# A change to a kernel

A Trainium2 kernel in raw Bass for eight cores. Each change is traced through the code before it is run; then its result is given, and at the end why.

## The inputs

The reference program's inputs, by name, type and shape, before any split over the cores:

~~~text
L0_attn_hidden_states: float32 [2, 1024, 256]
L0_attn_Wq: float32 [256, 256]
L0_attn_Wk: float32 [256, 64]
L0_attn_Wv: float32 [256, 64]
L0_attn_Wo: float32 [256, 256]
L0_ffn_w1: float32 [704, 256]
L0_ffn_w2: float32 [704, 256]
L0_ffn_w3: float32 [256, 704]
L1_attn_wq: float32 [2048, 256]
L1_attn_wk: float32 [512, 256]
L1_attn_wv: float32 [512, 256]
L1_attn_wo: float32 [256, 2048]
L1_ffn_w1: float32 [1024, 256]
L1_ffn_b1: float32 [1024]
L1_ffn_w2: float32 [256, 1024]
L1_ffn_b2: float32 [256]
~~~

## The kernel

This version passes the check below. Parts that the changes do not touch are left out, as marked.

~~~python
from contextlib import ExitStack
import numpy as np
import concourse.bass as bass
from concourse import mybir
F32 = mybir.dt.float32
F16 = mybir.dt.float16
U32 = mybir.dt.uint32
ALU = mybir.AluOpType
ACT = mybir.ActivationFunctionType
AX = mybir.AxisListType
CORES = 8
P = 128
B, S, DM = 2, 1024, 256
CPR = CORES // B
# ... lines 15 to 19 left out
NT = len(ROWS)
ORDER = (0, 2, 1)
NOWN = OWN // P
GROUPS = ((0, WIN + P), (WIN + P, SO))
# ... lines 24 to 26 left out
NK = S // P
KC = DM // P
# ... lines 29 to 35 left out
GQC = [G0 * (b - a) for a, b in GROUPS]
MT = [(g, j, i) for g in range(NG) for j in range(KV0) for i in range(GQC[g] // P)]
NH = GQC[0] // P
GJ = [(g, j) for g in range(NG) for j in range(KV0)]
NST = len(GJ) * NK
QTILES = -(-SO // P)
TW = 4 * D0
F0 = 704
FC0 = [P] * (F0 // P) + [F0 % P]
# ... lines 45 to 48 left out
NQB = P // QB
# ... lines 50 to 54 left out
F1 = 1024
NF1 = F1 // P
U_PIECES = 8
# ... lines 58 to 60 left out
def build(nc, x_in, cos0, sin0, cos1, sin1, ident, pick, mask, wqkv0, wo0, w1, w2, w3,
          wq1, wk1, wv1, wo1, f1w1, f1b1, f1w2, f1b2, out):
    ctx = ExitStack()
    with ctx:
        def sb(name, shape, dt=F32):
            return ctx.enter_context(nc.sbuf_tensor(name, shape, dt))
        def sem(name):
            return ctx.enter_context(nc.semaphore(name))
        psum = ctx.enter_context(nc.psum_tensor("psum", [P, 8, BANK], F32))
        def bank(i):
            return psum[:, i, :]
        def bank16(i):
            return psum[:, i, :].bitcast(F16)
        def shared(name, words):
            area = sb(name, [P, words])
            def part():
                at = [0]
                def cut(cols, dt=F32):
                    n = cols if dt == F32 else cols // 2
                    a = area[:, at[0]:at[0] + n]
                    at[0] += n
                    assert at[0] <= words, (name, at[0], words)
                    return a if dt == F32 else a.bitcast(dt)
                return cut
            return part
        id32 = sb("id32", [P, P])
        id16 = sb("id16", [P, P], F16)
        pick_s = sb("pick_s", [P, P])
        mask16 = sb("mask16", [P, 2, LQ], F16)
        c0 = sb("c0", [P, NK, 8])
        s0 = sb("s0", [P, NK, 8])
        c1 = sb("c1", [P, NT, 32])
        s1 = sb("s1", [P, NT, 2, 32])
        wqkv0_s = sb("wqkv0_s", [P, KC, QKV0])
        wo0_s = sb("wo0_s", [P, KV0, DM])
        wq1_s = sb("wq1_s", [P, KC, H1 * D1])
        wk1_s = sb("wk1_s", [P, KC, NR])
        wv1_s = sb("wv1_s", [P, KC, NR])
        wo1_s = sb("wo1_s", [P, H1 * D1 // P, DM])
        t1 = sb("t1", [P, KC, F0], F16)
        t2 = sb("t2", [P, KC, F0], F16)
        t3 = sb("t3", [P, NF0, DM], F16)
        u1 = sb("u1", [P, KC, F1], F16)
        u2 = sb("u2", [P, NF1, DM], F16)
        b1c = sb("b1c", [P, NF1])
# ... lines 106 to 113 stand in the diff
        xqhi = sb("xqhi", [P, KC, SO], F16)
        xqlo = sb("xqlo", [P, KC, SO], F16)
        halves0 = sb("halves0", [P, KC, 2, NR], F16)
        stats = sb("stats", [P, NLN, 6])
        mv = sb("mv", [P, NLN, 2])
        rstd = sb("rstd", [P, NLN])
        mhalf = sb("mhalf", [P, 2])
        xhi = sb("xhi", [P, KC, SO], F16)
        xlo = sb("xlo", [P, KC, SO], F16)
        KT1 = sb("KT1", [P, GP1, SO])
        area0 = shared("area0", 3 * NK * DM)
        cut = area0()
        xk = cut(NK * DM).rearrange("p (t d) -> p t d", t=NK)
        xkn = cut(NK * DM).rearrange("p (t d) -> p t d", t=NK)
        xkT = cut(KC * S).rearrange("p (k s) -> p k s", k=KC)
        cut = area0()
        Vb = cut(NOWN * NQB * GP1 * P).rearrange("p (b g d) -> p b g d", b=NOWN * NQB, g=GP1)
        NFR = 4
        gate = cut(NFR * GN).rearrange("p (r n) -> p r n", r=NFR)
        hhi = cut(8 * SO, F16).rearrange("p (f n) -> p f n", f=8)
        area1 = shared("area1", 7936)
        cut = area1()
        QTf = cut(H0 * SO, F16)
        QT = [QTf[:, H0 * a:H0 * b].rearrange("p (h s) -> p h s", h=H0) for a, b in GROUPS]
        KT = cut(KV0 * S, F16).rearrange("p (h s) -> p h s", h=KV0)
        V0 = cut(NK * KV0 * QD).rearrange("p (t g d) -> p t g d", t=NK, g=KV0)
        PR = 4
# ... lines 141 to 163 left out
        mneg = sb("mneg", [P, len(MT) + 2 * NH], F16)
        warm = sb("warm", [P, BANK], F16)
        vals = sb("vals", [P, NT, NR])
        less16 = sb("less16", [P, 2 * KC * F1 // U_PIECES], F16)
        area2 = shared("area2", 2 * KC * F0 + NF0 * DM + 2 * KC * F1)
        cut = area2()
        raw1 = cut(KC * F0)
        raw2 = cut(KC * F0)
        raw3 = cut(NF0 * DM)
        raw4 = cut(KC * F1)
        raw5 = cut(NF1 * DM)
        cut = area2()
        rA = cut(2 * NR).rearrange("p (r n) -> p r n", r=2)
        rB = cut(2 * NR).rearrange("p (r n) -> p r n", r=2)
        rot = cut(2 * NR).rearrange("p (r n) -> p r n", r=2)
        QT1 = cut(2 * G1 * P).rearrange("p (r c s) -> p r c s", r=2, c=G1)
        xk_loaded = [sem(f"xk_loaded{i}") for i in range(4)]
        ident_loaded = sem("ident_loaded")
        loaded = sem("loaded")
        rawt_loaded = sem("rawt_loaded")
        rawu_loaded = sem("rawu_loaded")
        x_loaded = sem("x_loaded")
        wo0_zeroed = sem("wo0_zeroed")
        wo0_loaded = sem("wo0_loaded")
        l1_loaded = sem("l1_loaded")
        wo1_loaded = sem("wo1_loaded")
        x_stored = sem("x_stored")
# ... lines 191 to 197 stand in the diff
        warm_zeroed = sem("warm_zeroed")
        q_zeroed = sem("q_zeroed")
        k_filled = sem("k_filled")
        prep = sem("prep")
        vb_zeroed = sem("vb_zeroed")
        stat_done = sem("stat_done")
        var_ready = sem("var_ready")
        eps_added = sem("eps_added")
        rstd_ready = sem("rstd_ready")
        xn_ready = sem("xn_ready")
        xn_moved = sem("xn_moved")
        xT_ready = sem("xT_ready")
        qkv_ready = sem("qkv_ready")
        v0_out = sem("v0_out")
        rope_mul = sem("rope_mul")
        rope_done = sem("rope_done")
        hi_done = sem("hi_done")
        lo_done = sem("lo_done")
        qa_ready = sem("qa_ready")
        qb_ready = sem("qb_ready")
        kT_ready = sem("kT_ready")
        qa_moved = sem("qa_moved")
        qb_moved = sem("qb_moved")
        kT_moved = sem("kT_moved")
        half_ready = sem("half_ready")
        half_done = sem("half_done")
        comb_done = sem("comb_done")
        max_ready = sem("max_ready")
        max_done = sem("max_done")
        mrow_ready = sem("mrow_ready")
        mrow_moved = sem("mrow_moved")
# ... lines 229 to 231 left out
        osum_done = sem("osum_done")
# ... lines 233 to 277 left out
        MM = pe.matmul
        LN_ORDER = [(0, t) for t in range(NK)] + [(1, 0), (1, 2), (2, 0), (2, 2), (1, 1), (2, 1), (3, 0), (3, 1)]
        def ln_index(use, t):
            return LN_ORDER.index((use, t))
        def ln_stats(e, use, t):
            i = ln_index(use, t)
            rows = P if use == 0 else ROWS[t]
            src = xk[:, t, :] if use == 0 else x[0:rows, t, :]
            dve.bn_stats(stats[0:rows, i, :], src).then_inc(stat_done, 1)
            e.wait_ge(stat_done, i + 1)
            dve.bn_aggr(mv[0:rows, i, :], stats[0:rows, i, :]).then_inc(var_ready, 1)
        def ln_pow(e, use, t, n=1):
            i = ln_index(use, t)
            rows = P if use == 0 else ROWS[t]
            r = rstd[0:rows, i:i + n]
            e.wait_ge(var_ready, i + n)
            pool.tensor_scalar(r, mv[0:rows, i:i + n, 1], EPS, None, ALU.add).then_inc(eps_added, n)
            e.wait_ge(eps_added, i + n)
            pool.tensor_tensor(r, r, mhalf[0:rows, 0:n], ALU.pow).then_inc(rstd_ready, n)
        def ln_norm(e, use, t):
            i = ln_index(use, t)
            rows = P if use == 0 else ROWS[t]
            e.wait_ge(rstd_ready, i + 1)
            if use >= 2:
                e.wait_ge(xn_moved, ln_index(use - 1, t) + 1)
            src, dst = (xk[:, t, :], xkn[:, t, :]) if use == 0 else (x[0:rows, t, :], xn[0:rows, t, :])
            dve.tensor_scalar(dst, src, mv[0:rows, i, 0:1], rstd[0:rows, i:i + 1], ALU.subtract, ALU.mult).then_inc(xn_ready, 1)
        def ln_turn(e, use, t, dst):
            rows = P if use == 0 else ROWS[t]
            src = xkn[:, t, :] if use == 0 else xn[0:rows, t, :]
            e.wait_ge(xn_ready, ln_index(use, t) + 1)
# ... lines 309 to 315 stand in the diff
            "max max row max max max max out row max max max ").split()
        LATE_SLOTS = (
            "row out max max max out max row max max max out max row out out ").split()
        SINGLE = {("row", 0): 6, ("row", 5): 4, ("out", 3): 0, ("out", 4): 4, ("row", 6): 3, ("out", 5): 3, ("row", 7): 0,
                  ("out", 6): 1, ("out", 7): 6}
        slots = []
        pair = 0
        counts = {"half": 0, "max": NH, "row": 0, "out": 0}
        for kind in EARLY_SLOTS + LATE_SLOTS:
            late = len(slots) >= len(EARLY_SLOTS)
            if (kind, counts[kind]) in SINGLE:
                b = SINGLE[kind, counts[kind]]
            else:
                b = 0 if late else pair
                pair = 2 - pair
            slots.append((kind, counts[kind], b))
            counts[kind] += 1
        def max_tiles(r):
            return [m for m in range(len(MT)) if MT[m][0:2] == GJ[r]]
        nth = [[s[0] for s in slots[:n + 1]].count(kind) for n, (kind, _, _) in enumerate(slots)]
        def emptied(n):
            kind = slots[n][0]
            signal = {"half": half_done, "max": max_done, "row": mrow_moved, "out": o_done}[kind]
            return signal, nth[n] + (NH if kind == "half" else 0)
        def last_use(b, before):
            return max(n for n in range(before) if slots[n][2] == b)
        def half_bank(i):
            return 7 if i % 2 else 5
        def query_pieces(u):
            for g, (a, b) in enumerate(GROUPS):
# ... lines 346 to 348 left out
        def exp_count(step, part=0):
            return 2 * step + part if step < SB else 2 * SB + step - SB
        def score_bank(step, part=0):
            return 4 + (2 * step + part) % 3 if step < SB else 5 + (step - SB) % 2
        def group_size(step):
            a, b = GROUPS[GJ[step // NK][0]]
# ... lines 355 to 396 left out
        def normalise(e, engine, u):
            e.wait_ge(rc_done, u + 1)
            v = sE[:, u % 2, :].rearrange("p (m c) -> p m c", c=QB)
            engine.tensor_tensor(v, v, sboth[:, u % 2, :].unsqueeze(2).to_broadcast([P, NM, QB]), ALU.mult).then_inc(nrm_done, 1)
        V_ORDER = (0, 2, 1)
        VP = tuple((q, part, ev) for q in range(NQB) for part in range(2) for ev in range(2))
        def value_moves(i):
            t = V_ORDER[i]
            first = NQB * t if t < NOWN else -1
            return [(q, part, ev, first + q + part) for q, part, ev in VP
                    if q < ROWS[t] // QB and 0 <= first + q + part < NOWN * NQB]
# ... lines 408 to 430 left out
        def _(e):
# ... lines 432 to 437 left out
            loads(rawt_loaded,
                  (raw1.rearrange("p (k f) -> p k f", k=KC), w1.rearrange("(k p) f -> p k f", p=P)),
                  (raw2.rearrange("p (k f) -> p k f", k=KC), w2.rearrange("(k p) f -> p k f", p=P)),
                  (raw3.rearrange("p (k f) -> p k f", f=DM)[:, 0:5, :], w3[0:640, :].rearrange("(k p) f -> p k f", p=P)),
                  (raw3[0:64, 5 * DM:], w3[640:704, :]))
            loads(rawu_loaded,
                  (raw4.rearrange("p (k f) -> p k f", k=KC), f1w1.rearrange("(k p) f -> p k f", p=P)),
                  (raw5.rearrange("p (k f) -> p k f", f=DM), f1w2.rearrange("(k p) f -> p k f", p=P)))
# ... lines 446 to 451 left out
            loads(l1_loaded,
                  (mask16[:].rearrange("p a n -> p (a n)"), mask),
                  (c1[:].rearrange("p t c -> p (t c)"), cos1),
                  (s1[:].rearrange("p t a c -> p (t a c)"), sin1),
# ... lines 456 to 458 left out
            loads(wo1_loaded,
                  (wo1_s[:], wo1.rearrange("(k p) f -> p k f", p=P)),
                  (b1c[:], f1b1),
                  (b2r[:], f1b2.rearrange("(a n) -> a n", a=1).to_broadcast([P, DM])))
            for i in range(NT):
# ... lines 464 to 466 left out
                for q, part, ev, b in value_moves(i):
                    quad = QB * (2 * part + ev)
# ... lines 469 to 475 left out
        def _(e):
# ... lines 477 to 479 left out
            def half(m, second, b):
                MM(bank(b), queries(m), KT[:, MT[m][1], second * BANK:(second + 1) * BANK], start=True, stop=True).then_inc(half_ready, 1)
            e.wait_ge(warm_zeroed, 1)
            def keep_warm(n, b):
                for _ in range(n):
                    MM(bank(b), warm[:, 0:P], warm[:], start=True, stop=True)
# ... lines 486 to 491 left out
            def qkv0(u):
# ... lines 493 to 498 left out
                first = 0 if u < QTILES else H0 * D0
                for k in range(KC):
                    last = MM(bank(2 + u % 2)[:, first:QKV0], xkT[:, k, u * P:(u + 1) * P], wqkv0_s[:, k, first:],
                              start=(k == 0), stop=(k == KC - 1))
                last.then_inc(qkv_ready, 1)
            def turn_qk(u):
# ... lines 505 to 507 left out
                groups = ((4, 0, 8, qa_ready, qa_moved), (5, 8, 16, qb_ready, qb_moved), (6, 16, 20, kT_ready, kT_moved))
# ... lines 509 to 516 left out
            def first_half(i):
                if i == 0:
# ... lines 519 to 522 left out
                    e.wait_ge(kT_moved, NK // 2)
                if i >= 2:
                    e.wait_ge(half_done, i - 1)
                half(i, 0, half_bank(i))
            def slot(n):
                kind, which, b = slots[n]
                before = [] if kind == "row" and which == 0 else [m for m in range(n) if slots[m][2] == b or (b == 1 and slots[m][0:3:2] == ("max", 0))]
# ... lines 530 to 532 left out
                if (kind, which) == ("row", 5):
                    e.wait_ge(exp_done, exp_count(SB))
                if (kind, which) in (("row", 6), ("out", 5)):
                    e.wait_ge(lo2_done, 1)
                if n == 0:
                    e.wait_ge(kT_moved, NK)
                    e.wait_ge(rope_mul, NK)
                    e.wait_ge(v0_out, NK)
                if kind == "half":
                    half(which, 1, b)
                elif kind == "max":
                    kv = MT[which][1]
                    for part in range(2):
                        last = MM(bank(b + part), queries(which), KT[:, kv, part * BANK:(part + 1) * BANK], start=True, stop=True)
                    last.then_inc(max_ready, 1)
                elif kind == "row":
                    if which == 0:
                        e.wait_ge(comb_done, 1)
                    else:
                        e.wait_ge(max_done, max_tiles(which)[-1] + 1 - NH)
                    dst = psum[TW:TW + 1, b, :].bitcast(F16)
                    for i, m in enumerate(max_tiles(which)):
                        last = MM(dst[:, i * P:(i + 1) * P], mneg[:, m:m + 1], id16[:],
                                  start=True, stop=True, is_transpose=True, tile_position=(0, TW))
                    last.then_inc(mrow_ready, 1)
                else:
                    n = group_size(NK * which)
                    if which == 0:
# ... lines 561 to 568 stand in the diff
                used = [exp_count(n, i) for n in range(max(0, step - 2), step) for i in range(2 if n < SB else 1)
                        if score_bank(n, i) == score_bank(step, part)]
                if used:
                    e.wait_ge(exp_done, used[-1] + 1)
                first, heads = (G0 * j + 2 * part, 2) if g == 0 else (G0 * j, G0)
                q = QT[g][:, first:first + heads, :].rearrange("p h s -> p (h s)")
                MM(bank(score_bank(step, part))[:, 0:heads * group_size(step)], KT[:, j, kt * P:(kt + 1) * P], q,
                   start=True, stop=True).then_inc(st_ready, 1)
            def products(step):
                r, kt = divmod(step, NK)
                n = group_size(step)
                if kt == 0 and r >= 1:
                    e.wait_ge(osum_done, r)
                e.wait_ge(exp_done, exp_count(step + 1))
                for h in range(G0):
                    last = MM(psum[QD * h:QD * h + QD, 7, 0:n], V0[:, kt, GJ[r][1], :], prob0[:, step % PR, h * n:(h + 1) * n],
                              start=(kt == 0), stop=(kt == NK - 1), tile_position=(0, QD * h))
                last.then_inc(pv_done, 1)
            def out0(t, j):
                last = MM(bank(WO_BANK[t])[0:ROWS[t], 0:DM], on[:, j, COL0[t]:COL0[t] + ROWS[t]], wo0_s[:, j, :],
                          start=(j == 0), stop=(j == KV0 - 1))
                if j == KV0 - 1:
                    last.then_inc(wo_ready, 1)
            def turn0(g):
                a, b = GROUPS[g]
                dst = bank(TURN_BANK[g])[:, 0:KC * (b - a)].rearrange("p (k s) -> p k s", k=KC)
                for t in GTILES[g]:
                    ln_turn(e, 1, t, dst[:, :, COL0[t] - a:COL0[t] - a + ROWS[t]])
            def up0(g, f):
                a, b = GROUPS[g]
                n, size = up_index(0, g, f), FC0[f]
                if f == 0:
                    e.wait_ge(qstep, 3 * 4)
                    e.wait_ge(lo2_done, g + 1)
                    if g == 0:
                        e.wait_ge(o_done, KV0 + 1)
                if f >= 2:
                    e.wait_ge(hid_done, n - 1)
                o = bank(UP_BANKS[g][f % 2])[0:size, 0:2 * GN].rearrange("p (w s) -> p w s", w=2)
                for i, w in enumerate((t1, t2)):
                    for k in range(KC):
                        for part, xs in enumerate((xhi, xlo)):
                            last = MM(o[:, i, 0:b - a], w[:, k, f * P:f * P + size], xs[:, k, a:b],
                                      start=(k == 0 and part == 0), stop=(k == KC - 1 and part == 1))
                last.then_inc(up_ready, 1)
            def down0(t):
# ... lines 615 to 619 left out
                for f, size in enumerate(FC0):
                    e.wait_ge(hlo_done, up_index(0, g, f) + 1)
                    for part, hs in enumerate((hhi, hlo)):
                        last = MM(bank(DOWN_BANK[t])[0:ROWS[t], 0:DM], hs[0:size, f, COL0[t]:COL0[t] + ROWS[t]], t3[0:size, f, :],
                                  start=(f == 0 and part == 0), stop=(f == NF0 - 1 and part == 1))
# ... lines 625 to 631 left out
            def halves_product(o, t, piece):
# ... lines 633 to 636 left out
                for i, (xs, k, w) in enumerate(terms):
                    last = MM(o[0:rows, :], xs[:, k, cols], w[:, k, :], start=(i == 0), stop=(i == len(terms) - 1))
# ... lines 639 to 648 left out
            def attend(step):
                if step < 0:
# ... lines 651 to 653 left out
                else:
                    if step + 1 < NST:
                        scores0(step + 1, 0)
                    if step >= 1:
                        products(step - 1)
                    if step + 1 < SB:
                        scores0(step + 1, 1)
# ... lines 661 to 692 left out
            def scores(u):
# ... lines 694 to 703 left out
                MM(bank(o)[:, 0:LQ], id16[:], mask16[:, 1 if s == 0 else 0, :], start=True, stop=False, skip_group_check=True)
                for q in range(NQB):
                    for part in range(2):
                        k0 = (NQB * s + q + 1 - part) * QB
                        for ev in range(2):
                            quad = 32 * (2 * part + ev)
                            rows = slice(ev * D1, (ev + 1) * D1)
                            last = MM(psum[quad:quad + 32, o, q * P:(q + 1) * P], KT1[rows, gp, k0:k0 + QB],
                                      QT1[rows, u % 2, :, q * QB:(q + 1) * QB],
                                      start=False, stop=True, tile_position=(ev * D1, quad), skip_group_check=True)
                last.then_inc(sc_ready, 1)
            def outputs(u):
# ... lines 716 to 725 left out
                for q in range(NQB):
                    o = bank(6).rearrange("p (h s) -> p h s", h=G1)[:, :, q * QB:(q + 1) * QB]
                    last = MM(o, Vb[:, NQB * s + q, gp, :],
                              PT[:, u % 2, q * P:(q + 1) * P].rearrange("p (h s) -> p h s", h=G1), start=True, stop=True)
                last.then_inc(pv1_ready, 1)
            def out1(u):
# ... lines 732 to 738 left out
                for h in range(G1):
                    last = MM(bank(7)[:, s * DM:(s + 1) * DM], OT1[:, u % 2, h, :], wo1_s[:, G1 * gp + h, :],
# ... lines 741 to 746 left out
            def up1(t, f):
# ... lines 748 to 757 left out
                for k in range(KC):
                    for part, xs in enumerate((xhi, xlo)):
                        last = MM(bank(up1_bank(t, f))[:, 0:P], u1[:, k, f * P:(f + 1) * P], xs[:, k, a:b],
                                  start=(k == 0 and part == 0), stop=(k == KC - 1 and part == 1))
                last.then_inc(up_ready, 1)
            def down1(t):
                a, b = columns(1, t)
                e.wait_ge(sT_done, NU)
                for f in range(NF1):
                    e.wait_ge(hlo_done, up_index(1, t, f) + 1)
                    for part, hs in enumerate((hhi, hlo)):
                        last = MM(bank(4 + t)[:, 0:DM], hs[:, f, a:b], u2[:, f, :],
                                  start=(f == 0 and part == 0), stop=(f == NF1 - 1 and part == 1))
                last.then_inc(down_ready, 1)
            for n in range(3):
                turn_keys(n)
            qkv0(0)
            qkv0(1)
            turn_keys(3)
            turn_keys(4)
            qkv0(2)
            qkv0(3)
            turn_keys(5)
            for n in range(2):
                turn_qk(n)
                qkv0(n + 4)
            turn_keys(6)
            turn_keys(7)
            for n in range(2, 4):
                turn_qk(n)
                qkv0(n + 4)
            for n in range(2):
                turn_qk(n + 4)
                first_half(n)
            for n in range(2, 4):
                first_half(n)
                turn_qk(n + 4)
            first_half(4)
            keep_warm(2, 4)
            slot(0)
            slot(1)
            keep_warm(2, 4)
# ... lines 800 to 805 stand in the diff
            attend(1)
            for n in range(2, 4):
                attend(n)
                slot(n + 8)
            attend(4)
            for n in range(5, 11):
                attend(n)
                slot(n + 7)
            attend(11)
            for n in range(12, 19):
                attend(n)
                slot(n + 6)
            attend(19)
            for n in range(20, 23):
                attend(n)
                slot(n + 5)
            attend(23)
            for n in range(24, 29):
                attend(n)
                slot(n + 4)
            attend(29)
            for n in range(30, 33):
                attend(n)
                slot(n + 3)
            attend(33)
            attend(34)
            slot(36)
            slot(37)
# ... lines 834 to 957 left out
        def _(e):
            e.dma_start(id32[:], ident).then_inc(ident_loaded, 16)
            for dst, src in ((wqkv0_s[:], wqkv0.rearrange("(k p) f -> p k f", p=P)),
                             (c0[:].rearrange("p t c -> p (t c)"), cos0), (s0[:].rearrange("p t c -> p (t c)"), sin0)):
                e.dma_start(dst, src).then_inc(loaded, 16)
            sums = ((P, raw1), (P, raw2), (P, raw3[:, 0:5 * DM]), (64, raw3[0:64, 5 * DM:]), (P, raw4), (P, raw5))
            def weight_sum(n):
# ... lines 965 to 968 left out
                else:
                    e.wait_ge(absdone, n)
                sizes = work16[0:rows, 0:raw.shape[1]] if n < 4 else (u1, u2)[n - 4][:].rearrange("p k f -> p (k f)")
                act.activation(sizes, raw, ACT.Abs, accum_out=wabs[0:rows, n:n + 1]).then_inc(absdone, 1)
# ... lines 973 to 1005 left out
            def row(r):
                g, j = GJ[r]
                b = [s[2] for s in slots if s[0:2] == ("row", r)][0]
# ... lines 1009 to 1011 left out
            def output_sums(r):
                n = group_size(NK * r)
                e.wait_ge(pv_done, (r + 1) * NK)
                if r >= 1:
                    e.wait_ge(o_done, r)
                act.copy(osum[:, 0:n], bank(7)[:, 0:n]).then_inc(osum_done, 1)
            def exps0(step):
                g = GJ[step // NK][0]
                n = (2 if g == 0 else G0) * group_size(step)
                for part in range(2 - g):
                    e.wait_ge(st_ready, exp_count(step, part) + 1)
                    if step >= PR:
                        e.wait_ge(pv_done, step - PR + 1)
                    act.activation(prob0[:, step % PR, part * n:(part + 1) * n], bank(score_bank(step, part))[:, 0:n], ACT.Exp,
# ... lines 1026 to 1096 left out
            row(0)
            for n in range(7):
                exps0(n)
            row(1)
# ... lines 1101 to 1106 left out
            row(2)
# ... lines 1108 to 1113 left out
            row(3)
# ... lines 1115 to 1119 left out
            row(4)
# ... lines 1121 to 1127 left out
            row(5)
# ... lines 1129 to 1138 left out
            row(6)
# ... lines 1140 to 1152 left out
            row(7)
# ... lines 1154 to 1182 left out
            move_heads(6)
            move_values(2)
            move_heads(7)
            for n in range(1, 3):
                exps(n + 2)
                move_heads(n + 7)
                move_outputs(n)
            move_outputs(3)
            exps(5)
            exps(6)
            move_outputs(4)
            move_heads(10)
            move_outputs(5)
            split_high(e, 1, 0)
            exps(7)
            for n in range(2):
                move_outputs(n + 6)
                gelus(0, n)
            for n in range(2, 8):
                gelus(0, n)
            split_high(e, 1, 1)
            for n in range(8):
                gelus(1, n)
        @block.vector
        def _(e):
            def half_max(i, second, b):
                e.wait_ge(half_ready, NH * second + i + 1)
# ... lines 1210 to 1216 stand in the diff
            def rope0(u):
                if u == 0:
                    e.wait_ge(loaded, 16 * 3)
                e.wait_ge(v0_out, u + 1)
                if u >= QR:
                    e.wait_ge(hi_done, u - QR + 1)
                    e.wait_ge(lo_done, u - QR + 1)
                if u >= 1:
                    e.wait_ge(rope_done, u)
                h0 = 0 if u < QTILES else H0
                nh = HD0 - h0
                qk = bank(2 + u % 2)[:, h0 * D0:HD0 * D0].rearrange("p (h d) -> p h d", d=D0)[:, :, 0:8]
                pair = qk.rearrange("p h (i two) -> p h i two", two=2)
                rb = ropeB[:, h0:, :].rearrange("p h (i two) -> p h i two", two=2)
                sn = s0[:, u, :].rearrange("p (i two) -> p i two", two=2)
                dve.tensor_tensor(ropeA[:, h0:, :], qk, c0[:, u, :].unsqueeze(1).to_broadcast([P, nh, 8]), ALU.mult)
                for o in range(2):
                    last = dve.tensor_tensor(rb[:, :, :, o], pair[:, :, :, 1 - o],
                                             sn[:, :, o].unsqueeze(1).to_broadcast([P, nh, 4]), ALU.mult)
                last.then_inc(rope_mul, 1)
                e.wait_ge(rope_mul, u + 1)
                dve.tensor_tensor(qk32[:, u % QR, h0:, 0:8], ropeA[:, h0:, :], ropeB[:, h0:, :], ALU.add).then_inc(rope_done, 1)
            def move_qa(u):
                e.wait_ge(qa_ready, u + 1)
                for g, a, b, r in query_pieces(u):
                    last = dve.tensor_copy(QT[g][0:TW, 0:8, a:b],
                                           bank16(4)[0:TW, :].rearrange("p (h s) -> p h s", h=8)[:, :, r:r + b - a])
                last.then_inc(qa_moved, 1)
            def move_k(u):
                e.wait_ge(kT_ready, u + 1)
                dve.tensor_copy(KT[0:TW, :, u * P:(u + 1) * P],
                                bank16(6)[0:TW, 0:4 * P].rearrange("p (h s) -> p h s", h=4)).then_inc(kT_moved, 1)
            def first_half_max(i):
                half_max(i, 0, half_bank(i))
            def empty(n):
                kind, which, b = slots[n]
                if kind == "half":
                    half_max(which, 1, b)
                    if which == NH - 1:
                        e.wait_ge(half_done, 2 * NH)
                        first = len(MT)
                        dve.tensor_tensor(mneg[:, 0:NH], mneg[:, first:first + NH], mneg[:, first + NH:first + 2 * NH],
                                          ALU.min).then_inc(comb_done, 1)
                elif kind == "max":
                    e.wait_ge(max_ready, nth[n])
                    with nc.allow_low_precision(reason="a stabiliser: the same rounded value is in numerator and denominator"):
                        dve.tensor_reduce(mneg[:, which:which + 1], psum[:, b:b + 2, :], AX.XY, ALU.max,
                                          negate=True).then_inc(max_done, 1)
                elif kind == "out":
                    g, j = GJ[which]
                    first, end = GROUPS[g]
                    e.wait_ge(den_ready, which + 1)
                    if which >= 1:
                        e.wait_ge(o_done, which)
                    dve.reciprocal(orec[:, 0:end - first], bank(b)[:, 0:end - first]).then_inc(orec_done, 1)
                    e.wait_ge(orec_done, which + 1)
                    dve.tensor_tensor(on[:, j, first:end], osum[:, 0:end - first], orec[:, 0:end - first], ALU.mult).then_inc(o_done, 1)
            def residual(use, t, src, done):
                dve.tensor_tensor(x[0:ROWS[t], t, :], src, x[0:ROWS[t], t, :], ALU.add).then_inc(done, 1)
            def hidden(g, f):
# ... lines 1277 to 1281 left out
                dve.scalar_tensor_tensor(hid[0:size, n % NFR, 0:b - a], gate[0:size, n % NFR, 0:b - a], 1.0,
                                         bank(UP_BANKS[g][f % 2])[0:size, GN:GN + b - a], ALU.add, ALU.mult).then_inc(hid_done, 1)
            def after_down0(i):
# ... lines 1285 to 1287 left out
                dve.scalar_tensor_tensor(rows, bank(DOWN_BANK[t])[0:ROWS[t], 0:DM], 0.5, rows, ALU.mult, ALU.add).then_inc(xb_res, 1)
                e.wait_ge(xb_res, i + 1)
                ln_stats(e, 2, t)
            def after_out0(t):
# ... lines 1292 to 1294 left out
                residual(1, t, bank(WO_BANK[t])[0:ROWS[t], 0:DM], xa_res)
                e.wait_ge(xa_res, ORDER.index(t) + 1)
                ln_stats(e, 1, t)
            def rope(n):
# ... lines 1299 to 1306 left out
                dve.tensor_tensor(rA[0:rows, n % 2, :].rearrange("p (h c) -> p h c", c=32), ps.rearrange("p (h c) -> p h c", c=32),
                                  c1[0:rows, t, :].unsqueeze(1).to_broadcast([rows, 16, 32]), ALU.mult)
                half = ps.rearrange("p (h a c) -> p h a c", a=2, c=32)
                rb = rB[0:rows, n % 2, :].rearrange("p (h a c) -> p h a c", a=2, c=32)
                for a in range(2):
                    last = dve.tensor_tensor(rb[:, :, a, :], half[:, :, 1 - a, :],
                                             s1[0:rows, t, a, :].unsqueeze(1).to_broadcast([rows, 8, 32]), ALU.mult)
# ... lines 1314 to 1328 left out
                e.wait_ge(sT_done, u + 1)
                dve.tensor_reduce(smax[:, u % 2, :], sT[:, u % 2, :].rearrange("p (m c) -> p m c", c=QB), AX.X, ALU.max
                                  ).then_inc(mx_done, 1)
                e.wait_ge(mx_done, u + 1)
                both_parts(mboth, smax, u, ALU.max, mb_done)
            def denominators(u):
                e.wait_ge(ex_done, u + 1)
                if u >= 2:
                    e.wait_ge(nrm_done, u - 1)
                dve.tensor_reduce(ssum[:, u % 2, :], sE[:, u % 2, :].rearrange("p (m c) -> p m c", c=QB), AX.X, ALU.add
                                  ).then_inc(sm_done, 1)
                e.wait_ge(sm_done, u + 1)
                both_parts(sboth, ssum, u, ALU.add, sb_done)
                e.wait_ge(sb_done, u + 1)
                dve.reciprocal(sboth[:, u % 2, :], sboth[:, u % 2, :]).then_inc(rc_done, 1)
            def turn_back(u):
                e.wait_ge(nrm_done, u + 1)
                if u >= 2:
                    e.wait_ge(pv1_ready, u - 1)
                dve.transpose(PT[:, u % 2, :], sE[:, u % 2, :]).then_inc(pT_done, 1)
            def after_out1(t):
                e.wait_ge(op_done, GP1 * (t + 1))
                residual(3, t, bank(7)[:, t * DM:(t + 1) * DM], xc_res)
                e.wait_ge(xc_res, t + 1)
                ln_stats(e, 3, t)
            def ternary(n):
                w, part = divmod(n, U_PIECES // 2)
# ... lines 1356 to 1362 stand in the diff
                e.wait_ge(less_done, n + 1)
                dve.scalar_tensor_tensor((u1, u2)[w][:].rearrange("p k f -> p (k f)")[:, cols], raw, thr[:, 0, 3 + w:4 + w],
                                         less16[:], ALU.is_ge, ALU.subtract).then_inc(u_done, 1)
            def after_down1(t):
                e.wait_ge(down_ready, NT + t + 1)
                e.wait_ge(b2_done, t + 1)
                residual(4, t, bank(4 + t)[:, 0:DM], xd_res)
            for n in range(4):
                key_stats(n)
            for n in range(3):
                ln_norm(e, 0, n)
            for n in range(4, 8):
                key_stats(n)
            ln_norm(e, 0, 3)
            ln_norm(e, 0, 4)
            rope0(0)
            rope0(1)
            ln_norm(e, 0, 5)
            for n in range(2, 4):
                ln_norm(e, 0, n + 4)
                rope0(n)
            move_qa(0)
            move_k(0)
            rope0(4)
            for n in range(1, 3):
                move_qa(n)
                move_k(n)
            for n in range(3, 5):
                rope0(n + 2)
                move_k(n)
            first_half_max(0)
            rope0(7)
            for n in range(1, 3):
                move_k(n + 4)
                first_half_max(n)
            first_half_max(3)
            move_k(7)
# ... lines 1400 to 1406 stand in the diff
            for n in range(20, 26):
                empty(n)
            ternary(0)
            for n in range(27, 32):
                empty(n)
            for n in range(33, 36):
                empty(n)
            ternary(1)
            empty(37)
            empty(38)
            after_out0(0)
            after_out0(2)
            empty(39)
            ln_norm(e, 1, 0)
            ln_norm(e, 1, 2)
            empty(40)
            empty(41)
            split_low(e, 0, 0)
            empty(42)
            hidden(0, 0)
            for n in range(1, 3):
                hidden(0, n)
                empty(n + 43)
            hidden(0, 3)
            ternary(2)
            for n in range(4, 6):
                empty(n + 42)
                hidden(0, n)
            empty(48)
# ... lines 1436 to 1443 left out
            empty(50)
# ... lines 1445 to 1447 left out
            empty(51)
# ... lines 1449 to 1513 left out
            after_down1(0)
            after_down1(1)
        @block.gpsimd
        def _(e):
            pool.memset(mhalf[:], -0.5)
            pool.memset(warm[:].bitcast(U32), 0).then_inc(warm_zeroed, 1)
            pool.memset(wabs[:], 0.0).then_inc(wzero, 1)
            pool.memset(V0[:, :, :, D0 + 1:QD], 0.0).then_inc(prep, 1)
            pool.memset(V0[:, :, :, D0:D0 + 1], 1.0).then_inc(prep, 1)
            e.wait_ge(prep, 2)
            pool.memset(KT[TW:P, :, :].bitcast(U32), 0).then_inc(k_filled, 1)
            e.wait_ge(k_filled, 1)
            ln_pow(e, 0, 0, 2)
            ln_pow(e, 0, 2, 2)
            e.wait_ge(rstd_ready, 4)
            pool.memset(KT[TW:TW + 1, :, :].bitcast(U32), 0x3C003C00).then_inc(k_filled, 1)
            e.wait_ge(k_filled, 2)
            ln_pow(e, 0, 4, 2)
            e.wait_ge(ident_loaded, 16)
            pool.tensor_copy(id16[:], id32[:]).then_inc(id16_done, 1)
            ln_pow(e, 0, 6, 2)
            pool.memset(wo0_s[:], 0.0).then_inc(wo0_zeroed, 1)
            def qk_low(u):
                e.wait_ge(hi_done, u + 1)
                if u < QTILES:
                    q16 = T16[:, u % QR, 0:H0, :].rearrange("p h (r d) -> p h r d", r=4)
                    pool.tensor_tensor(q16[:, :, 1:4:2, :], qk32[:, u % QR, 0:H0, :].unsqueeze(2).to_broadcast([P, H0, 2, D0]),
                                       q16[:, :, 0:4:2, :], ALU.subtract)
# ... lines 1542 to 1565 stand in the diff
            def ternary(n):
                i, rows, raw, q = pieces[n]
# ... lines 1568 to 1573 stand in the diff
                e.wait_ge(qstep, 3 * n + 2)
                pool.tensor_tensor(q, q, less, ALU.subtract).then_inc(qstep, 1)
            def zero_values():
                e.wait_ge(qkv_ready, NK)
                pool.memset(Vb, 0.0).then_inc(vb_zeroed, 1)
            def rotate(n):
                rows = ROWS[PROJ[n][0]]
                e.wait_ge(pj_read, n + 1)
                if n >= 2:
                    e.wait_ge(tr_ready, n - 1)
                pool.tensor_tensor(rot[0:rows, n % 2, :], rA[0:rows, n % 2, :], rB[0:rows, n % 2, :], ALU.add).then_inc(pj_rot, 1)
            def add_bias(t):
                e.wait_ge(wo1_loaded, 16 * 3)
                e.wait_ge(xn_ready, ln_index(3, t) + 1)
# ... lines 1588 to 1596 stand in the diff
            weight_low(e, 1)
            ternary(2)
            ternary(3)
            ln_pow(e, 1, 0)
            ln_pow(e, 1, 2)
            weight_low(e, 2)
            for n in range(6):
                split_hidden(e, 0, 0, n)
            ln_pow(e, 2, 0)
            ln_pow(e, 2, 2)
            weight_low(e, 3)
            rotate(0)
            weight_low(e, 4)
            rotate(1)
            ln_pow(e, 1, 1)
            rotate(2)
            weight_low(e, 5)
            rotate(3)
            rotate(4)
            ln_pow(e, 2, 1)
            minus_max(e, pool, 0)
            rotate(5)
            minus_max(e, pool, 1)
            normalise(e, pool, 0)
            rotate(6)
            normalise(e, pool, 1)
            minus_max(e, pool, 2)
# ... lines 1624 to 1640 left out
def tables(chunk):
# ... lines 1642 to 1655 left out
    def packed(table):
        return np.ascontiguousarray(table.reshape(NK, P, -1).transpose(1, 0, 2).reshape(P, -1))
    key, query = np.arange(QB)[:, None], np.arange(QB)[None, :]
    own = np.where(key <= query, 0.0, MASKED)
    before = np.where(key >= query, 0.0, MASKED)
    mask = np.zeros((2, 2, QB, 2, NQB, G1, QB), np.float16)
    for part, block in enumerate((own, before)):
        mask[part] = block[None, :, None, None, None, :]
# ... lines 1664 to 1670 left out
def kernel(**inputs):
# ... lines 1672 to 1674 left out
    wq1 = a["L1_attn_wq"].T.reshape(DM, GP1, 2, G1, D1).transpose(0, 1, 3, 2, 4).reshape(DM, H1 * D1)
    wo1 = a["L1_attn_wo"].T.reshape(GP1, 2, G1, D1, DM).transpose(0, 2, 1, 3, 4).reshape(H1 * D1, DM)
# ... lines 1677 to 1685 left out
    for c in range(CORES):
        row, chunk = divmod(c, CPR)
        x_in = np.roll(a["L0_attn_hidden_states"][row], WIN - OWN * chunk, axis=0)
# ... lines 1689 to 1691 left out
    out = nc.dram_tensor("out_0", (OWN, DM), F32, kind="ExternalOutput").ap()
    build(nc, *args, out)
    r = run_bass_kernel_spmd(nc, cores, core_ids=list(range(CORES)))
    return np.concatenate([r.results[c]["out_0"] for c in range(CORES)], axis=0).reshape(B, S, DM)
~~~

## The check

Each version is built for the chip and then run in the instruction-level simulator with its race detector on. The run must end, and the outputs must be finite and agree with the reference within bounds. A version can fail by a data race, a semaphore race, a deadlock, NaN or inf, wrong values, a read of memory that it has not written, or a refusal by the build. The simulator fills memory that was never written with NaN and refuses most reads of bytes that still belong to an earlier tile. The race detector takes semaphore waits and drains, with what follows from them, as order. Queue order serves between TensorE's matmuls and transposes, except in the row-tile case below; on another engine it does not order a compute instruction's write after an earlier compute instruction's read, whatever the distance. It also counts as data races, when nothing orders them, two engines on one PSUM bank and 32-partition quadrant, reads included; two matmuls from different row tiles of one tiling mode into one bank and quadrant; and two Pool instructions in which different Q7 cores both read or both write the same 16 partitions, the cores being counted from each operand's start partition. A wait on an engine's compute instruction covers its earlier compute instructions. Most reads of SBUF or PSUM bytes last written under another tensor's name are refused, padding included.

## Change 1, to the kernel above

~~~diff
--- before.py
+++ after.py
@@ -106,8 +106,8 @@
         b2r = sb("b2r", [P, DM])
         work16 = sb("work16", [P, KC * F0], F16)
         wabs = sb("wabs", [P, 8])
-        wtot = sb("wtot", [P, 8])
-        thr = sb("thr", [P, 3, 5])
+        ones = sb("ones", [P, P])
+        thr = sb("thr", [P, 2, 5])
         NLN = NK + 2 * NT + NOWN
         x = sb("x", [P, NT, DM])
         xn = sb("xn", [P, NT, DM])
@@ -191,7 +191,9 @@
         id16_done = sem("id16_done")
         wzero = sem("wzero")
         absdone = sem("absdone")
-        thr_step = sem("thr_step")
+        ones_done = sem("ones_done")
+        sum_ready = sem("sum_ready")
+        thr_done = sem("thr_done")
         qstep = sem("qstep")
         less_done = sem("less_done")
         u_done = sem("u_done")
@@ -309,7 +311,8 @@
             for k in range(KC):
                 last = pe.transpose(dst[:, k, :], src[:, k * P:(k + 1) * P], id32[0:rows, 0:rows])
             last.then_inc(xn_moved, 1)
-        THR_STEPS = 5
+        SUM_BANK = 6
+        THR_OPS = 4
         SB = KV0 * NK
         EARLY_SLOTS = (
             "half half half half half max max row max max max max row max max max out max max row max max max out "
@@ -561,8 +564,16 @@
                         e.wait_ge(x_loaded, 16 * 3)
                     e.wait_ge(osum_done, which + 1)
                     MM(bank(b)[:, 0:n], pick_s[:], osum[:, 0:n], start=True, stop=True).then_inc(den_ready, 1)
+            def weight_totals():
+                e.wait_ge(ones_done, 1)
+                e.wait_ge(absdone, 6)
+                e.wait_ge(kT_moved, NK)
+                MM(bank(SUM_BANK)[:, 0:6], ones[:], wabs[:, 0:6], start=True, stop=False, skip_group_check=True)
+                MM(bank(SUM_BANK)[:, 2:3], ones[:], wabs[:, 3:4], start=False, stop=True, skip_group_check=True).then_inc(sum_ready, 1)
             def scores0(step, part):
                 r, kt = divmod(step, NK)
+                if (step, part) == (1, 0):
+                    e.wait_ge(thr_done, THR_OPS)
                 g, j = GJ[r]
                 if kt == 0 and part == 0:
                     e.wait_ge(mrow_moved, r + 1)
@@ -800,6 +811,7 @@
             for n in range(2, 8):
                 slot(n)
             keep_warm(2, 4)
+            weight_totals()
             for n in range(-1, 1):
                 attend(n)
                 slot(n + 9)
@@ -1210,7 +1222,15 @@
                 with nc.allow_low_precision(reason="a stabiliser: the same rounded value is in numerator and denominator"):
                     at = len(MT) + NH * second + i
                     dve.tensor_reduce(mneg[:, at:at + 1], bank(b), AX.X, ALU.max, negate=True).then_inc(half_done, 1)
+            dve.memset(ones[:], 1.0).then_inc(ones_done, 1)
             dve.memset(QTf[TW:P, :].bitcast(U32), 0).then_inc(q_zeroed, 1)
+            def thresholds():
+                e.wait_ge(sum_ready, 1)
+                for row, sign in enumerate((1.0, -1.0)):
+                    dve.tensor_scalar(thr[:, row, 0:3], bank(SUM_BANK)[:, 0:3], sign * 0.5 / (DM * F0), sign * 0.5e-8, ALU.mult, ALU.add
+                                      ).then_inc(thr_done, 1)
+                    dve.tensor_scalar(thr[:, row, 3:5], bank(SUM_BANK)[:, 4:6], sign / (DM * F1), 0.7, ALU.mult, ALU.mult
+                                      ).then_inc(thr_done, 1)
             def key_stats(t):
                 e.wait_ge(xk_loaded[t // 2], 16)
                 ln_stats(e, 0, t)
@@ -1356,7 +1376,7 @@
                 cols = slice(part * 2 * KC * F1 // U_PIECES, (part + 1) * 2 * KC * F1 // U_PIECES)
                 raw = (raw4, raw5)[w][:, cols]
                 if n == 0:
-                    e.wait_ge(thr_step, 2 * THR_STEPS)
+                    e.wait_ge(thr_done, THR_OPS)
                 else:
                     e.wait_ge(u_done, n)
                 dve.tensor_scalar(less16[:], raw, thr[:, 1, 3 + w:4 + w], None, ALU.is_le).then_inc(less_done, 1)
@@ -1400,7 +1420,9 @@
             first_half_max(4)
             for n in range(7):
                 empty(n)
-            for n in range(8, 12):
+            empty(8)
+            thresholds()
+            for n in range(9, 12):
                 empty(n)
             for n in range(13, 19):
                 empty(n)
@@ -1542,24 +1564,6 @@
                 k16 = T16[:, u % QR, H0:HD0, :].rearrange("p h (r d) -> p h r d", r=4)
                 pool.tensor_tensor(k16[:, :, 2:4, :], qk32[:, u % QR, H0:HD0, :].unsqueeze(2).to_broadcast([P, KV0, 2, D0]),
                                    k16[:, :, 0:2, :], ALU.subtract).then_inc(lo_done, 1)
-            def thresholds(w):
-                a, b = ((0, 3), (3, 5))[w]
-                s0, s1 = ((0, 4), (4, 6))[w]
-                e.wait_ge(absdone, s1)
-                first = THR_STEPS * w
-                pool.partition_all_reduce(wtot[:, s0:s1], wabs[:, s0:s1], P, bass.bass_isa.ReduceOp.add).then_inc(thr_step, 1)
-                e.wait_ge(thr_step, first + 1)
-                if w == 0:
-                    pool.tensor_tensor(wtot[:, 2:3], wtot[:, 2:3], wtot[:, 3:4], ALU.add).then_inc(thr_step, 1)
-                    e.wait_ge(thr_step, first + 2)
-                    pool.tensor_scalar(thr[:, 2, 0:3], wtot[:, 0:3], 1.0 / (DM * F0), 1e-8, ALU.mult, ALU.add).then_inc(thr_step, 1)
-                    e.wait_ge(thr_step, first + 3)
-                    pool.tensor_scalar(thr[:, 0, 0:3], thr[:, 2, 0:3], 0.5, None, ALU.mult).then_inc(thr_step, 1)
-                else:
-                    pool.tensor_scalar(thr[:, 0, 3:5], wtot[:, 4:6], 1.0 / (DM * F1), 0.7, ALU.mult, ALU.mult).then_inc(thr_step, 3)
-                e.wait_ge(thr_step, first + 4)
-                pool.tensor_scalar(thr[:, 1, a:b], thr[:, 0, a:b], -1.0, None, ALU.mult).then_inc(thr_step, 1)
-                e.wait_ge(thr_step, first + THR_STEPS)
             flat = "p k f -> p (k f)"
             pieces = ((0, P, raw1, t1[:].rearrange(flat)), (1, P, raw2, t2[:].rearrange(flat)),
                       (2, P, raw3[:, 0:5 * DM], t3[:, 0:5, :].rearrange(flat)), (2, 64, raw3[0:64, 5 * DM:], t3[0:64, 5, :]))
@@ -1568,6 +1572,8 @@
                 less = work16[0:rows, 0:raw.shape[1]]
                 if n:
                     e.wait_ge(qstep, 3 * n)
+                else:
+                    e.wait_ge(thr_done, THR_OPS)
                 pool.tensor_scalar(q, raw, thr[0:rows, 0, i:i + 1], None, ALU.is_gt).then_inc(qstep, 1)
                 e.wait_ge(qstep, 3 * n + 1)
                 pool.tensor_scalar(less, raw, thr[0:rows, 1, i:i + 1], None, ALU.is_lt).then_inc(qstep, 1)
@@ -1588,9 +1594,7 @@
                 pool.tensor_tensor(x[:, t, :], x[:, t, :], b2r[:], ALU.add).then_inc(b2_done, 1)
             for n in range(8):
                 qk_low(n)
-            thresholds(0)
             ternary(0)
-            thresholds(1)
             weight_low(e, 0)
             zero_values()
             ternary(1)
~~~

### Trace

1. Hunks in order.
- Tiles: `wtot` [P,8] is replaced by `ones` [P,P] in fp32, and `thr` drops its third row. Growth is 512 - 32 - 20 = 460 bytes per partition.
- Semaphores: `thr_step` goes; `ones_done`, `sum_ready` and `thr_done` come.
- Constants: `SUM_BANK = 6` and `THR_OPS = 4` replace `THR_STEPS = 5`.
- TensorE: `weight_totals()` is defined, with two matmuls into bank 6. `scores0` gains a wait on `thr_done` at (1, 0).
- TensorE order: `weight_totals()` is called after slots 2 to 7 and `keep_warm(2, 4)`, before `attend(-1)`.
- VectorE: a memset of `ones` and a `thresholds()` of four `tensor_scalar` instructions reading bank 6.
- VectorE `ternary`: its first wait becomes `thr_done` 4.
- VectorE order: `thresholds()` runs between `empty(8)` and `empty(9)`.
- Pool: `thresholds(w)` and its two calls are removed; `ternary(0)` gains a wait on `thr_done` 4.

2. Arithmetic. `MM(bank(SUM_BANK)[:, 0:6], ones[:], wabs[:, 0:6], start=True` puts the partition sum of each column in every partition. The second matmul adds column 3 to column 2 with `start=False`. The Trainium skill's PSUM page says that such a matmul adds where the written bit is set, and the first matmul set columns 0 to 5. Column 2 thus holds both parts of w3, as the removed `wtot[:, 2:3] + wtot[:, 3:4]` did. Row 0 of `thr` is 0.5*sum/(DM*F0) + 0.5e-8, equal to half of the old value; row 1 is its negative. Columns 3 and 4 come from sums 4 and 5, times 0.7/(DM*F1). The formulas close.

3. Operands. `ones` and `wabs` are fp32 in SBUF, the output is fp32 in PSUM. VectorE reads one PSUM tensor and writes SBUF. `ones` is written by the first VectorE instruction and awaited through `ones_done`. `wabs` is zeroed by Pool, which matters for rows 64 to 127 of column 3, as the sum of that piece covers only 64 rows. The wait on `wzero` would stand in lines 965 to 968, left out. No fault is visible in the operands.

4. Waits lost with the Pool block. `thresholds` on Pool waited for `absdone` 4 and 6. Pool's `ternary(0)` overwrites `work16`, which the Abs activations wrote. It now waits for `thr_done` 4, which follows `sum_ready`, which follows `absdone` 6. VectorE's `ternary(0)` has the same chain. `thr_done` has only VectorE's four increments, so the value 4 means all of them. This closes.

5. Who else uses bank 6 before `weight_totals`? First, the key transposes: `(6, 16, 20, kT_ready, kT_moved)`. `e.wait_ge(kT_moved, NK)` covers VectorE's last read of those. Next, the slots. The early list is half x5 (slots 0 to 4), max, max (5, 6), row (7), max (8). `SINGLE = {("row", 0): 6, ...` gives slot 7 bank 6. The question is whether slot 7's result has left the bank when the sums are written.

6. Slot 7 on TensorE: `dst = psum[TW:TW + 1, b, :].bitcast(F16)` with b = 6 and the tile column at TW. Transposes of `mneg` go to that row of bank 6, with `mrow_ready` as the signal. The reader is ScalarE's `row(0)`, which takes `b` from the slot table, again 6. Its body is in lines 1009 to 1011, left out, but `emptied` names `mrow_moved` as the signal that a "row" bank is empty.

7. The next TensorE instructions are `keep_warm(2, 4)`, in bank 4 with no wait, then `weight_totals()`. Its waits are `ones_done` 1, `absdone` 6 and `kT_moved` NK. None is `mrow_moved`. The first matmul then writes columns 0 to 5 of bank 6 on all 128 partitions, row TW included: its first 24 bytes are the first 12 fp16 values of the row. The printed wait for the move is `e.wait_ge(mrow_moved, r + 1)` in `scores0`, reached from the attention steps after `weight_totals`.

8. Could `absdone` 6 order the write after ScalarE's read? A wait on an engine's compute instruction covers its earlier compute instructions, so it would, if `weight_sum(5)` came after `row(0)` on ScalarE. The printed order is `row(0)`, then at once `for n in range(7): exps0(n)`. `exps0(0)` waits for `st_ready` 1, given by `scores0(0, 0)`, which TensorE issues after `weight_totals`. A `weight_sum` after `exps0(0)` would therefore be a cycle: TensorE waiting for `absdone` 6, ScalarE for `st_ready` 1. So either all six sums precede `row(0)`, and nothing orders its read before the new write, or some come after the exponentials and the kernel hangs. The calls are in omitted lines. The first case is the likely one, since the change leaves ScalarE's schedule alone.

9. Do `kT_moved` or `ones_done` give the order instead? Both are on VectorE. `ones_done` comes from the first instruction of its stream, and `kT_moved` NK is already awaited at slot 0, before slot 7's transposes exist. Neither can follow a read of slot 7's result. The finding holds: TensorE writes bank 6, quadrant 96 to 127, while ScalarE's read of it is not ordered. The PSUM page of the Trainium skill calls such a pair a bank collision by bank and quadrant, even with disjoint columns. Here the bytes overlap too.

10. The other end of bank 6. Scores at (0,0), (0,1), (1,0) take banks 4, 5, 6. The wait `(step, part) == (1, 0)` for `thr_done` 4 protects VectorE's read. `thresholds()` sits after `empty(8)`; slot 8 is issued after `attend(-1)` and before `attend(0)`, where `scores0(1, 0)` is issued. So VectorE reaches `thresholds()` without needing bank 6, and no new cycle stands here.

11. Weighing. The formulas, the released bank and the replaced Pool waits close. The entry to bank 6 does not: `weight_totals` follows the row-0 transposes with no wait for `mrow_moved` 1. The first failure is forecast as a data race between TensorE's sum matmul and ScalarE's `row(0)` read; damaged maxima would follow from it. A deadlock is the smaller alternative, if a weight sum is placed after the first exponentials.

Verdict before the run: it fails with a data race (chance of passing: 4 in 100).

### Result

The version failed with a data race.

~~~text
PsumBankConflict: PSUM bank conflict (core 0): Activation READ(psum) and the earlier PE WRITE(psum) both use PSUM bank 6, partitions 64-95, and nothing orders them: the earlier instruction is PE instruction #153 and engine Activation is only synchronized with PE instructions through #149.
Prior Instruction I-351 :  PE Matmult out=[dt.float32@psum_set+3074:[[4096, 128], [1, 1]]] in=[dt.float32@wabs_set+3:[[8, 128], [1, 1]], dt.float32@ones_set:[[128, 128], [1, 128]]] start_tensor_calc=False stop_tensor_calc=True tile_size=(128, 128) tile_position=(0, 0)  update:S[sum_ready]++1
Current Instruction I-1928 : ACT TensorCopy wait:S[mrow_ready]>=1 out=[dt.float16@area1_set+1015808:[[15872, 1], [1, 640]]] in=[dt.float16@psum_set+530432:[[8192, 1], [1, 640]]]  update:S[mrow_moved]++1
~~~

## Trying a fix

Steps 7 and 9 found this fault: PE #153 is the second sum matmul, Activation I-1928 is `row(0)`'s copy, and #149 is slot 7's last transpose. The message corrects step 9's quadrant to partitions 64-95. The repair makes `weight_totals` wait for `mrow_moved` 1.

~~~diff
--- before.py
+++ after.py
@@ -567,4 +567,5 @@
             def weight_totals():
                 e.wait_ge(ones_done, 1)
+                e.wait_ge(mrow_moved, 1)
                 e.wait_ge(absdone, 6)
                 e.wait_ge(kT_moved, NK)
~~~

I-1928 itself raises `mrow_moved`, so both sum matmuls now follow its read of bank 6. The copy waits for `mrow_ready` 1, already issued, and `scores0(0, 0)` asked for the same count anyway, so a new cycle is unlikely. The exit from bank 6 is held by `thr_done` 4. What remains is a second fault in left-out lines, such as a missing order on `wabs`, or in the written bits of the two-matmul sum. Chance of passing: 90 in 100.

The patched version passed the check.

The run confirms that waiting for `mrow_moved` 1 ends the conflict and brings no deadlock; the patched version was not run on a chip. The patch cures the fault. It gives up only the overlap of the two sum matmuls with the row copy, and the count is one that `scores0(0, 0)` asks for anyway. The same wait placed just before the call of `weight_totals()` would serve equally. The forecast's doubts about `wabs` and the written bits found no support.

## Why change 1 failed

The deciding rule is that two engines may not use one PSUM bank and quadrant without order; it comes from the check and from the PSUM page. Before the change, the next write to bank 6, by `scores0(1, 0)`, stood behind `e.wait_ge(mrow_moved, r + 1)` of step (0, 0).

On a chip. The same harm would follow (not run): the first matmul overwrites the row's first 12 fp16 values whenever it precedes the copy, and the PSUM page makes an overlapping access a collision.

The trace in hindsight. Steps 5 to 7 decided it: slot 7 in bank 6, and no `mrow_moved` among the waits of `weight_totals`. Step 9 is false in "quadrant 96 to 127": the copy's start 530432 = 64·8192 + 6144 is partition 64, bank 6. The omitted value of `D0` left that quadrant a guess; the fault does not depend on it.

Step 8 rested on left-out calls of `weight_sum`. The failing run settles its doubt: I-351 passed `absdone` 6 before the copy, so the sums come ahead of `row(0)`, and the deadlock branch falls; the patched version ran to its end. Step 3's `wzero` wait and step 6's body of `row` were left out; the message confirms the latter's read of bank 6.

To carry over. When a new matmul borrows a PSUM bank, find that bank's last user, here in the slot tables, and check that the new waits order the write after its last access. That can be the reader's own signal, here `mrow_moved`, or a signal that follows it; the signal of an earlier user alone does not do.
